# A change to a kernel

A Trainium2 kernel in raw Bass. Each change is traced through the code before it is run; then its result is given, and at the end why.

## The inputs

From the reference program:

~~~python
kernel_name = 'mk_vit_tower_cls_d1_tok_img1024_r4_2eb281'
~~~

The reference program's inputs, by name, type and shape:

~~~text
x: float32 [16, 3, 256, 256]
cls_tok: float32 [1, 1, 256]
L0_attn_in_proj_w: float32 [768, 256]
L0_attn_in_proj_b: float32 [768]
L0_attn_out_w: float32 [256, 256]
L0_attn_out_b: float32 [256]
L0_ffn_w1: float32 [1024, 256]
L0_ffn_conv_w: float32 [1024, 1, 3]
L0_ffn_conv_b: float32 [1024]
L0_ffn_w2: float32 [256, 1024]
~~~

## The kernel

This version passes the check below. Parts that the changes do not touch are left out, as marked.

~~~python
from contextlib import ExitStack
import concourse.bass as bass
from concourse import mybir
ALU = mybir.AluOpType
ACT = mybir.ActivationFunctionType
AX = mybir.AxisListType.X
F32 = mybir.dt.float32
F16 = mybir.dt.float16
BF16 = mybir.dt.bfloat16
I32 = mybir.dt.int32
P = 128
B, CH, H, W = 16, 3, 256, 256
D = 256
S = H + 1
TOPK = 27
SCALE_SLOTS = ((), (), (0, 1), (2, 3), (4, 5, 6), (7,), (8,), (), (9, 10), (11, 12, 13), (14, 15), ())
# ... lines 17 to 20 left out
GB = 4
GROUPS = B // GB
BLK = P // GB
ROWS = H // BLK
ROW9 = ROWS + 1
# ... lines 26 to 30 left out
FF = 1024
FT = FF // P
DT = D // P
# ... lines 34 to 36 left out
ROUND = 1.5 * 2.0 ** 23
TINY = 1e-36
EPS = 1e-5
C_IDENT, C_IOTA, C_MEAN, C_MEANC, C_ONES = 0, 128, 256, 384, 512
# ... lines 41 to 44 left out
def constants():
# ... lines 46 to 51 left out
    same = (p[:, None] // BLK == q[None] // SLOTS) & (q[None] % SLOTS == SLOTS - 1)
    c[:, C_MEAN:C_MEAN + P] = same
    c[:, C_MEANC:C_MEANC + P] = same & (p[:, None] % BLK == 0)
# ... lines 55 to 60 left out
    c[:, C_COL + K_FIRST] = p % BLK == 0
    c[:, C_COL + K_EPS] = EPS
    return c
class Chain:
    def __init__(self, eng, sem, base=0, lag=0):
        self.eng, self.sem, self.base, self.lag, self.n = eng, sem, base, lag, 0
# ... lines 67 to 73 left out
    def row(self, f):
        if f == 1:
            self.all()
def tower_kernel(nc, x, cls_tok, w_in, b_qk, b_v, w_out, b_out, w1, conv_w, conv_b, w2, const, out):
# ... lines 78 to 84 left out
    with ExitStack() as ctx:
        def sb(name, shape, dt=F32):
            return ctx.enter_context(nc.sbuf_tensor(name, shape, dt))
        def sem(name):
            return ctx.enter_context(nc.semaphore(name))
        banks = [ctx.enter_context(nc.psum_tensor(f"bank{i}", [P, 512], F32)) for i in range(8)]
        cst = sb("cst", [P, C_WIDTH])
        ident = cst[:, C_IDENT:C_IDENT + P]
        iota = cst[:, C_IOTA:C_IOTA + P]
        ones = cst[:, C_ONES:C_ONES + P]
# ... lines 95 to 108 stand in the diff
        bo_row = sb("bo_row", [P, D])
        cw = sb("cw", [P, FT, 3])
        cb = sb("cb", [P, FT])
        alpha = sb("alpha", [P, 2])
        e9 = sb("e9", [P, ROW9])
        small = sb("small", [P, 16, ROW9])
        small2 = sb("small2", [P, 3, ROW9])
        token = sb("token", [P, 8, ROW9])
        onehot = sb("onehot", [P, ROW9, P])
        onehotT = sb("onehotT", [P, ROW9, P])[:, :, :]
        slot9 = sb("slot9", [P, ROW9])
        xT = sb("xT", [P, DT, GB, S])
        topk = sb("topk", [GB, 6, S])
        best = sb("best", [GB, 4, 8])
        cnt = sb("cnt", [GB, 2])
        clsslot = sb("clsslot", [GB, BLK])
        red = sb("red", [P, ROW9, 30])
        def arena(name, words):
            mem, used = sb(name, [P, words]), [0]
            def take(n):
                used[0] += n
                assert used[0] <= words, (name, used)
                return mem[:, used[0] - n:used[0]]
            def again():
                used[0] = 0
            return take, again
        take, again = arena("arena1", 18 * CH * W)
        tmp = [[take(CH * W).rearrange("p (c w) -> p c w", c=CH) for _ in range(7)] for _ in range(2)]
        edge = take(4 * CH * W).rearrange("p (r c w) -> p r c w", r=4, c=CH)
# ... lines 138 to 144 stand in the diff
        stage, stage2 = take(FT * D), take(FT * D)
        again()
        y8 = take(ROWS * D).rearrange("p (r w) -> p r w", w=D)
        qtokT = take(DT * P).rearrange("p (t n) -> p t n", t=DT)
        qT = take(DT * P).rearrange("p (t n) -> p t n", t=DT)
        onecls = take(P)
        kT = take(2 * DT * S).rearrange("p (f t n) -> p f t n", f=2, t=DT)
        V = take(2 * 2 * D).rearrange("p (f t n) -> p f t n", f=2, t=2)
        qbd = take(DT * HEADS_HALF * SLOTS).rearrange("p (t h q) -> p t h q", t=DT, q=SLOTS)
        attn = take(4 * S).rearrange("p (g n) -> p g n", g=4)
        attnT = take(2 * 2 * 2 * P).rearrange("p (f t n) -> p f t n", f=2, t=2)
        attnT2 = take(2 * 2 * P).rearrange("p (f n) -> p f n", f=2)
        ctxm = take(DT * HEADS_HALF * SLOTS).rearrange("p (t h q) -> p t h q", t=DT, q=SLOTS)
        ctxT = take(DT * P).rearrange("p (t n) -> p t n", t=DT)
        osel = qtokT.rearrange("p t n -> p (t n)")
        sm = take(4 * 4).rearrange("p (k g) -> p k g", k=4)
        again()
        f4 = take(FT * ROW9 * P).rearrange("p (t j b r) -> p t j b r", t=FT, j=ROW9, b=GB)
        def fq_tile(t):
            room = f4[:, t - 1, :, :, :].rearrange("p j b r -> p (j b r)") if t else xT.rearrange("p t b n -> p (t b n)")
            return room[:, 0:ROW9 * P // 2].bitcast(BF16)
        gpad = sb("gpad", [P, 4, S + 2])
        ydw = xT.rearrange("p t b n -> p (t b) n")
# ... lines 168 to 178 stand in the diff
            elif t < 7:
                room, first = onehotT.rearrange("p r n -> p (r n)"), 4
            else:
                room, first = wout.rearrange("p t n -> p (t n)"), 7
# ... lines 183 to 195 left out
        vstep_u = sem("vstep_u"); vstep = sem("vstep"); vstep0 = sem("vstep0")
# ... lines 197 to 201 left out
        conv_psum = sem("conv_psum"); conv_taken = sem("conv_taken")
# ... lines 203 to 230 left out
        qbd_ready = sem("qbd_ready")
        score_psum = sem("score_psum"); score_max = sem("score_max")
        exps = sem("exps"); attn_ready = sem("attn_ready")
        attnT_psum = sem("attnT_psum"); attnT_taken = sem("attnT_taken")
# ... lines 235 to 242 stand in the diff
        fmax_ready = sem("fmax_ready"); fmaxT_psum = sem("fmaxT_psum"); fmaxT_taken = sem("fmaxT_taken")
        diag2_ready = sem("diag2_ready"); row2_psum = sem("row2_psum"); row2_taken = sem("row2_taken")
        fq_ready = sem("fq_ready"); o_psum = sem("o_psum"); o_taken = sem("o_taken")
        out_ready = sem("out_ready"); out_done = sem("out_done")
        A0, A1, B0, B1, C0, C1, T0, T1 = banks
        def load_images(queue, g, batches=range(GB)):
            for b in batches:
                lo = b * BLK
                body = x[bass.ds((g * GB + b) * CH, CH), :, :].rearrange("c (p r) w -> p c r w", r=ROWS)
                for c in range(CH):
                    queue.dma_start(img[lo:lo + BLK, c, 1:ROWS + 1, 1:W + 1], body[:, c]).then_inc(img_in, 16)
                queue.dma_start(img[lo + 1:lo + BLK, :, 0, 1:W + 1],
                                body[0:BLK - 1, :, ROWS - 1, :]).then_inc(img_in, 16)
                queue.dma_start(img[lo:lo + BLK - 1, :, ROWS + 1, 1:W + 1],
                                body[1:BLK, :, 0, :]).then_inc(img_in, 16)
        block = ctx.enter_context(nc.Block())
        @block.sync
        def _(sp):
# ... lines 261 to 264 left out
            sp.dma_start(h9[:, ROWS, :], cls_tok[0:1, :].to_broadcast([P, D])).then_inc(const_in, 16)
# ... lines 266 to 273 left out
            sp.dma_start(bv_row[:, :], b_v[0:1, :].to_broadcast([P, D])).then_inc(const_in, 16)
            sp.dma_start(bo_row[:, :], b_out[0:1, :].to_broadcast([P, D])).then_inc(const_in, 16)
            sp.dma_start(cw[:, :, :], conv_w).then_inc(const_in, 16)
            sp.dma_start(cb[:, :], conv_b).then_inc(const_in, 16)
            def group(g, first=False, last=False):
# ... lines 279 to 284 left out
                if first:
                    sp.wait_ge(e_ready, 1)
                    sp.dma_start(ec_dram, e9[0:1, ROWS:ROW9]).then_inc(e_out, 16)
                    sp.wait_ge(e_out, 16)
                    sp.dma_start(topk[:, 0, 0:1], ec_dram.to_broadcast([GB, 1])).then_inc(erow_in, 16)
# ... lines 290 to 292 left out
                sp.dma_start(topk[:, 0, 1:S], e_dram.rearrange("(b r) j -> b (r j)", b=GB)).then_inc(erow_in, 16)
# ... lines 294 to 296 left out
                sp.dma_start(s_dram.rearrange("(b r) j -> b (r j)", b=GB), topk[:, 4, 1:S]).then_inc(slots_out, 16)
# ... lines 298 to 302 left out
                sp.dma_start(slot9[:, ROWS:ROW9], c_dram).then_inc(slot9_in, 16)
            def store(g):
                sp.wait_ge(out_ready, g + 1)
                for b in range(GB):
                    sp.dma_start(out[bass.ds(g * GB + b, 1), 1:S, :].rearrange("o (p r) d -> (o p) r d", r=ROWS),
                                 out9[b * BLK:(b + 1) * BLK, 0:ROWS, :]).then_inc(out_done, 16)
                sp.dma_start(out[bass.ds(g * GB, GB), 0, :], out9[0:P:BLK, ROWS, :]).then_inc(out_done, 16)
# ... lines 310 to 323 left out
        def _(dve):
# ... lines 325 to 329 left out
            def bc(a, n):
                return a.unsqueeze(2).to_broadcast([a.shape[0], a.shape[1], n])
            def hi(out_, in_):
                return v.tensor_scalar(out_.bitcast(I32), in_.bitcast(I32), HI_MASK, None, ALU.bitwise_and)
            def tt(o, a, b, op):
                return v.tensor_tensor(o, a, b, op)
# ... lines 336 to 354 left out
            def exact_root(step, val, o, n_root, ready=None):
                rows = val.shape[1]
# ... lines 357 to 420 left out
            def magnitude_rows(g, i, slot):
# ... lines 422 to 432 left out
                for f in F:
                    gy = tmp[f][1]
                    u.row(f)
                    tt(gy, gy, px(2 * i + f + 2, 2), ALU.subtract).then_inc(gy_ready, 1)
# ... lines 437 to 493 left out
                for f in F:
                    a, b, mx, mn, mh, ml, t = tmp[f]
                    u.row(f)
                    stt(b, b, -QGRID, t, ALU.add, ALU.subtract).then_inc(ratio, 1)
                slot(3)
                for f in F:
                    a, b, mx, uu = tmp[f][0:4]
                    dve.wait_ge(rgrid, n2 + f + 1)
                    stt(a, uu, -RGRID, b, ALU.add, ALU.subtract).then_inc(resid, 1)
# ... lines 503 to 511 left out
                for f in F:
                    a, b, mx, uu, hsq, lsq, t = tmp[f]
                    u.row(f)
# ... lines 515 to 521 left out
                for f in F:
                    rsq, b = tmp[f][0:2]
                    dve.wait_ge(root16sq, n2 + f + 1)
                    u(tt(rsq, b, rsq, ALU.subtract))
# ... lines 526 to 531 left out
                for f in F:
                    s1, xp = tmp[f][5:7]
                    u.row(f)
                    tt(xp, s1, sh16[:, f], ALU.subtract).then_inc(rstep, 1)
# ... lines 536 to 539 left out
                for f in F:
                    rsq, x1 = tmp[f][0], tmp[f][4]
                    u(tt(rsq, rsq, x1, ALU.subtract))
                slot(7)
                for f in F:
                    rsq, xsq = tmp[f][0:2]
                    dve.wait_ge(rstepsq, n2 + f + 1)
                    u(tt(rsq, rsq, xsq, ALU.subtract))
# ... lines 548 to 560 left out
                for f in F:
                    rsq, t = tmp[f][0], tmp[f][6]
                    u(tt(h9[:, bass.ds(2 * i + f, 1), :].rearrange("p o w -> p (o w)"), t[:, 0, :], rsq[:, 2, :], ALU.add))
                u.all()
                dve.wait_ge(edge_moved, n2 + 2)
# ... lines 566 to 573 stand in the diff
                    for i in conv:
                        t = i % FT
                        yd, gp = (ydw, ydw_odd)[i // FT][:, t, :], gpad[:, i % 4, tap:tap + S]
                        if tap == 0:
# ... lines 578 to 586 left out
                                ins.then_inc(y_conv, 1)
                            else:
                                w(ins)
                for i in scale:
# ... lines 591 to 608 stand in the diff
                                       f4[:, :, :, bass.ds(b, 1), :].rearrange("p t j o r -> p j (o r) t"), AX, ALU.max,
                                       apply_absolute_value=True)
            def ffn_quantize(step, gf, batches, meanwhile_1, meanwhile_2):
                am, sc, dq = small2[:, 0, :], small2[:, 1, :], small2[:, 2, :]
                for b in batches:
                    ins = hidden_maxima(gf, b)
                ins.then_inc(fmax_ready, 1)
                meanwhile_1()
                for k in range(3):
                    dve.wait_ge(fmaxT_psum, gf * 3 + k + 1)
                    bank = (T0, T1, C0)[k]
                    nr = (4, 4, 1)[k]
                    v.tensor_reduce(am[:, 4 * k:4 * k + nr], bank[:, 0:nr * P].rearrange("p (r n) -> p r n", n=P),
                                    AX, ALU.max).then_inc(fmaxT_taken, 1)
                dve.wait_ge(fmaxT_taken, gf * 3 + 3)
# ... lines 624 to 626 left out
                step(v.tensor_scalar(dq, am, alpha[:, 1:2], None, ALU.mult))
                tt(onehot[:, :, :], ident.unsqueeze(1).to_broadcast([P, ROW9, P]), bc(sc, P), ALU.mult).then_inc(diag2_ready, 1)
                meanwhile_2()
                dve.wait_ge(row2_taken, gf * 3 + 3)
                u = Chain(dve, vquant, gf * QUANT_STEPS, lag=1)
                f3 = f4.rearrange("p t j b r -> p t (j b r)")
                for t in range(FT + 1):
                    if t < FT:
                        u(tt(f3[:, t, :], f3[:, t, :], s2B.rearrange("p j b r -> p (j b r)"), ALU.mult))
                    else:
                        u.all()
                    if t > 0:
                        if t > 1:
                            dve.wait_ge(fq_ready, gf * FT + t - 1)
                        v.tensor_scalar(fq_tile(t - 1), f3[:, t - 1, :], ROUND, ROUND,
                                        ALU.add, ALU.subtract).then_inc(fq_ready, 1)
                assert u.n == QUANT_STEPS, u.n
            def ffn_result(step, gf):
                dq = small2[:, 2, :]
                for k in range(5):
                    dve.wait_ge(o_psum, gf * 5 + k + 1)
                    r0, r1 = 2 * k, min(2 * k + 2, ROW9)
                    for r in range(r0, r1):
                        ins = stt(out9[:, r, :], (A0, A1, C0, C1, B0)[k][:, (r - r0) * D:(r - r0 + 1) * D],
                                  dq[:, r:r + 1], out9[:, r, :], ALU.mult, ALU.add)
                    ins.then_inc(o_taken, 1)
                dve.wait_ge(o_taken, gf * 5 + 5)
                v.memset(small[:, 15, 0:1], 0.0).then_inc(out_ready, 1)
                dve.wait_ge(out_ready, gf + 1)
                settle()
            ones_row = topk[:, 5, :]
            def select(step, g):
# ... lines 659 to 680 left out
                v.tensor_copy(clsslot[:, :], slot[:, 0:1].to_broadcast([GB, BLK])).then_inc(slots_ready, 1)
# ... lines 682 to 685 left out
            def selected_tokens(step, g):
                dve.wait_ge(qtok_psum, g + 1)
                v.tensor_copy(qtokT, C0[:, 0:DT * P].rearrange("p (t n) -> p t n", t=DT)).then_inc(qtok_taken, 1)
            def values(step, g, b):
                dve.wait_ge(v_psum, g * GB + b + 1)
                tt(V[:, b % 2], B0[:, :].rearrange("p (t n) -> p t n", t=2),
                   bv_row[:, :].unsqueeze(1).to_broadcast([P, 2, D]), ALU.add).then_inc(v_taken, 1)
            def queries(step, g, b):
# ... lines 694 to 697 left out
                for t in range(DT):
                    ins = tt(qbd[:, t, :, :],
                             qT[:, t, b * SLOTS:(b + 1) * SLOTS].unsqueeze(1).to_broadcast([P, HEADS_HALF, SLOTS]),
                             bc(mask_h, SLOTS), ALU.mult)
                ins.then_inc(qbd_ready, 1)
            def score_maxima(step, g, b):
                nb = g * GB + b
                for hg in range(4):
                    dve.wait_ge(score_psum, nb * 4 + hg + 1)
                    ins = v.tensor_reduce(sm[:, 0, hg:hg + 1], (C0, C1, T0, T1)[hg][:, 0:S], AX, ALU.max, negate=True)
# ... lines 708 to 715 left out
            def context(step, g, b):
                nb = g * GB + b
                for t in range(DT):
                    dve.wait_ge(ctx_psum, nb * 2 + t + 1)
                    tt(ctxm[:, t, :, :], (T0, T1)[t][:, 0:HEADS_HALF * SLOTS].rearrange("p (h q) -> p h q", q=SLOTS),
                       bc(mask_h, SLOTS), ALU.mult).then_inc(ctx_taken, 1)
# ... lines 722 to 725 left out
            def attend(step, g):
                dve.wait_ge(osel_psum, g + 1)
                step(stt(osel, A0[:, 0:D], col(K_KEEP), bo_row[:, :], ALU.mult, ALU.add))
                dve.wait_ge(mean_psum, g + 1)
                stt(osel, A1[:, 0:D], 1.0 / S, osel, ALU.mult, ALU.add).then_inc(osel_ready, 1)
                for k in range(5):
                    dve.wait_ge(res_psum, g * 5 + k + 1)
                    r0, r1 = 2 * k, min(2 * k + 2, ROW9)
                    tt(out9[:, r0:r1, :], (A1, B0, B1, C0, C1)[k][:, 0:(r1 - r0) * D].rearrange("p (r n) -> p r n", n=D),
                       out9[:, r0:r1, :], ALU.add).then_inc(res_taken, 1)
                z = ln[0]
                total, nmean, sq, rms, rstd, am, sc, dq = (token[:, k, :] for k in range(8))
# ... lines 738 to 740 left out
                for row in range(ROW9):
                    ins = v.tensor_scalar(z[:, row, :], out9[:, row, :], nmean[:, row:row + 1], None, ALU.add)
# ... lines 743 to 747 left out
                step(v.tensor_scalar(am, am, 1e-5, None, ALU.max))
                step(v.reciprocal(sc, am))
                step(stt(sc, sc, 127.0, rstd, ALU.mult, ALU.mult))
                step(v.tensor_scalar(dq, am, alpha[:, 0:1], None, ALU.mult))
# ... lines 752 to 760 stand in the diff
            def first_rows(step, g):
                dve.wait_ge(img_in, g * IMG_IN + IMG_IN)
                for f in range(2):
# ... lines 764 to 801 left out
            first_rows(norm_step, 0)
            with dve.Fori(0, PAIRS) as i:
                magnitude_rows(0, i, lambda k: None)
# ... lines 805 to 811 stand in the diff
                dve.wait_ge((w1_in, w2_in)[k], 16)
                v.tensor_reduce(alpha[:, k:k + 1], raw, AX, ALU.add, apply_absolute_value=True).then_inc(wabs, 1)
            for k, (raw, dst) in enumerate(((stage, w1q), (stage2, w2q))):
                a = alpha[:, k:k + 1]
                dve.wait_ge(wsum, k + 1)
                step(v.tensor_scalar(a, (C0, C1)[k][:, 0:1], 1.0 / (FF * D), 1e-5, ALU.mult, ALU.max))
                step(v.reciprocal(small[:, 0, 0:1], a))
                step(v.tensor_scalar(raw, raw, small[:, 0, 0:1], ROUND, ALU.mult, ALU.add))
                step(v.tensor_scalar(raw, raw, ROUND, -1.0, ALU.subtract, ALU.max))
                step(v.tensor_scalar(dst.rearrange("p t n -> p (t n)"), raw, 1.0, None, ALU.min))
            step(v.tensor_scalar(alpha[:, :], alpha[:, :], 1.0 / 127.0, None, ALU.mult))
            v.memset(gpad[:, :, :], 0.0).then_inc(gpad_zero, 1)
            dve.wait_ge(gpad_zero, 1)
            norm_mean(norm_step, ROW9)
            norm_variance(norm_step, ROW9, 1)
            norm_tokens(norm_step, 0, ROW9)
            dve.wait_ge(vcls_psum, 1)
            norm_step(tt(vcls[:, :], C0[0:1, 0:D], bv_row[0:1, :], ALU.add))
            settle()
            assert norm_step.n == NORM_STEPS + 1, norm_step.n
            with dve.Fori(1, GROUPS) as g:
# ... lines 833 to 835 left out
                first_rows(norm_step, g)
                magnitude_rows(g, 0, slots_0(step, gl))
                magnitude_rows(g, 1, slots_1(step, gl))
# ... lines 839 to 845 stand in the diff
                ffn_result(step, gl)
                assert (norm_step.n, step.n) == (NORM_STEPS, G_STEPS), (norm_step.n, step.n)
            gl = GROUPS - 1
# ... lines 849 to 874 left out
        def _(act):
            s = nc.scalar
            def norm_squares(src, ready, g, rows):
                before = g * ROWS + (ROW9 - rows)
                for j in range(rows):
                    act.wait_ge(ready, before + j + 1)
                    ins = s.activation(ln[1][:, j, :], src(j), ACT.Square)
                ins.then_inc(squares, 1)
            def norm_roots(g, rows):
                act.wait_ge(root_in, g * 2 + 1)
                s.activation(small[:, 2, 0:rows], small[:, 1, 0:rows], ACT.Sqrt).then_inc(root_seed, 1)
                norm_squares(y_row, y_ready, g, rows)
                act.wait_ge(root_in, g * 2 + 2)
                s.activation(e9[:, 0:rows], small[:, 6, 0:rows], ACT.Sqrt).then_inc(root_seed, 1)
            def magnitude_rows(g, i, slot):
# ... lines 890 to 895 left out
                for f in F:
                    s.activation(edge[:, f], edge[:, 2 + f], ACT.Copy).then_inc(edge_moved, 1)
# ... lines 898 to 913 left out
                for f in F:
                    b = tmp[f][1]
                    act.wait_ge(quot, n2 + f + 1)
                    s.activation(b, b, ACT.Copy, bias=QGRID, scale=-1.0).then_inc(qgrid, 1)
                slot(2)
                for f in F:
                    b, uu = tmp[f][1], tmp[f][3]
                    act.wait_ge(ratio, n2 + f + 1)
                    s.activation(uu, b, ACT.Copy, bias=RGRID).then_inc(rgrid, 1)
# ... lines 923 to 949 left out
            def silu(gf, b, half, yd=ydw):
                fb = f4[:, :, :, bass.ds(b, 1), :].rearrange("p t j o r -> p t j (o r)")
                s.activation(fb[:, :, 0:ROWS, :], yd[:, :, 1:S].rearrange("p t (r j) -> p t j r", j=ROWS), ACT.Silu)
                s.activation(fb[:, :, ROWS, :], yd[:, :, 0:1].to_broadcast([P, FT, BLK]), ACT.Silu).then_inc(f_ready, 1)
                act.wait_ge(f_ready, gf * GB + b + 1)
# ... lines 955 to 960 stand in the diff
                for i in TAKE_SLOTS[k + 2]:
                    t = i % FT
                    act.wait_ge(conv_psum, nt + i + 1)
                    s.activation(ydw[:, t, :], (C0, C1, T0, T1)[i % 4][:, 0:S], ACT.Identity,
                                 bias=cb[:, t:t + 1]).then_inc(conv_taken, 1)
                if SILU_SLOTS[1] == k:
# ... lines 967 to 973 stand in the diff
                ins.then_inc(diagonals, 1)
            def ffn_tiles(gf, j, k):
                nt = (gf * GB + 2 * j) * FT
                for i in TILE_SLOTS[k]:
                    t = i % FT
                    act.wait_ge(gd_ready, nt + i + 1)
                    s.activation((ydw, ydw_odd)[i // FT][:, t, :], gpad[:, i % 4, 1:S + 1], ACT.Identity,
                                 scale=cw[:, t, 1:2], bias=cb[:, t:t + 1]).then_inc(mid_ready, 1)
                if k in TAIL_SILU:
                    half = TAIL_SILU.index(k)
                    act.wait_ge(y_conv, 2 * j + half + 1)
                    silu(gf, 2 * j + half, half, (ydw, ydw_odd)[half])
            def ffn_scales(gf):
                for k in range(3):
                    nr = (4, 4, 1)[k]
                    act.wait_ge(row2_psum, gf * 3 + k + 1)
                    s.activation(s2B[:, 4 * k:4 * k + nr, :, :].rearrange("p j b r -> p (j b r)"),
                                 (B0, B1, C1)[k][:, 0:nr * P], ACT.Copy).then_inc(row2_taken, 1)
            def tokens_transposed(g):
                for i in range(4):
                    t, k = i // 2, i % 2
                    act.wait_ge(yT_psum, g * 4 + i + 1)
                    if i == 0:
                        for c in range(DT):
                            s.activation(xT[:, c, :, 0:1], clsT[:, c:c + 1].unsqueeze(1).to_broadcast([P, GB, 1]), ACT.Copy)
                    s.activation(xT[:, t, :, 1 + k * P:1 + (k + 1) * P].rearrange("p b (j r) -> p b j r", j=4),
                                 (T0, T1)[i % 2][:, :].rearrange("p (j b r) -> p b j r", j=4, b=GB),
                                 ACT.Copy).then_inc(yT_taken, 1)
            def queries(g):
# ... lines 1003 to 1006 left out
                for k in range(3):
                    nr = (4, 4, 1)[k]
                    act.wait_ge(ohT_psum, g * 3 + k + 1)
                    s.activation(onehotT[:, 4 * k:4 * k + nr, :],
                                 (T0, T1, B1)[k][:, 0:nr * P].rearrange("p (r n) -> p r n", n=P),
                                 ACT.Copy).then_inc(ohT_taken, 1)
            def keys(g, b):
                for t in range(DT):
                    act.wait_ge(k_psum, (g * GB + b) * 2 + t + 1)
                    s.activation(kT[:, b % 2, t, :], (A0, A1)[t][:, 0:S], ACT.Identity,
                                 bias=bin_col[:, DT + t:DT + t + 1]).then_inc(k_taken, 1)
            def exponentials(g, b):
                act.wait_ge(score_max, g * GB + b + 1)
                for hg in range(4):
                    s.activation(attn[:, hg, :], (C0, C1, T0, T1)[hg][:, 0:S], ACT.Exp, scale=0.25,
                                 bias=sm[:, 1, hg:hg + 1], accum_out=sm[:, 2, hg:hg + 1]).then_inc(exps, 1)
            def weights_transposed(g, b):
                nb = g * GB + b
                for f in range(2):
                    act.wait_ge(attnT_psum, nb * 3 + f + 1)
                    s.activation(attnT[:, f, :, :], (C0, C1)[f][:, :].rearrange("p (t n) -> p t n", t=2),
                                 ACT.Copy).then_inc(attnT_taken, 1)
                act.wait_ge(attnT_psum, nb * 3 + 3)
                s.activation(attnT2[0:1, :, :].rearrange("p f n -> p (f n)"), B1[0:1, :], ACT.Copy).then_inc(attnT_taken, 1)
            def save_tokens(g):
                act.wait_ge(slot9_in, g * 32 + 32)
                s.activation(out9[:, :, :], h9[:, :, :], ACT.Copy).then_inc(h_saved, 1)
            def attend(g):
                total, nmean, sq, rms = (token[:, k, :] for k in range(4))
                for k in range(5):
                    act.wait_ge(res_taken, g * 5 + k + 1)
                    for row in range(2 * k, min(2 * k + 2, ROW9)):
                        ins = s.activation(ln[1][:, row, :], out9[:, row, :], ACT.Copy, accum_out=total[:, row:row + 1])
                ins.then_inc(sum2, 1)
                act.wait_ge(mean2, g + 1)
                for row in range(ROW9):
                    ins = s.activation(ln[2][:, row, :], out9[:, row, :], ACT.Square, bias=nmean[:, row:row + 1],
                                       accum_out=sq[:, row:row + 1])
# ... lines 1045 to 1071 stand in the diff
                    if k == 0: queries(g)
                    if k == 2: exponentials(g, 0)
                    if k == 3: keys(g, 1)
                    if k == 4: weights_transposed(g, 0)
# ... lines 1076 to 1092 left out
            with act.Fori(0, PAIRS) as i:
                magnitude_rows(0, i, lambda k: None)
            act.wait_ge(const_in, 16 * 6)
            norm_squares(lambda j: ln[0][:, j, :], d_ready, 0, ROW9)
            norm_roots(0, ROW9)
            for t in range(DT):
                act.wait_ge(clsT_psum, t + 1)
                s.activation(clsT[:, t:t + 1], (A0, A1)[t][:, 0:1], ACT.Copy).then_inc(clsT_taken, 1)
            tokens_transposed(0)
            with act.Fori(1, GROUPS) as g:
                gl = g - 1
                magnitude_rows(g, 0, slots_0(gl))
                magnitude_rows(g, 1, slots_1(gl))
                attend(gl)
                tap_diagonals(gl)
                with act.Fori(0, 2) as j:
                    magnitude_rows(g, 2 + j, lambda k: ffn_take(gl, j, k))
                norm_squares(lambda j: ln[0][:, j, :], d_ready, g, ROWS)
# ... lines 1111 to 1129 left out
        def _(pe):
            mm = nc.tensor.matmul
            tr = nc.tensor.transpose
            pe.wait_ge(const_in, 16 * 6)
            for k in range(2):
                pe.wait_ge(wabs, k + 1)
                mm((C0, C1)[k][:, 0:1], ones, alpha[:, k:k + 1], start=True, stop=True).then_inc(wsum, 1)
            pe.wait_ge(e_ready, 1)
            for t in range(DT):
                tr((A0, A1)[t][:, 0:P], y_row(ROWS)[:, t * P:(t + 1) * P], ident).then_inc(clsT_psum, 1)
            pe.wait_ge(weights_in, 32)
            pe.wait_ge(clsT_taken, DT)
            for k in range(DT):
                ins = mm(C0[0:1, 0:D], clsT[:, k:k + 1], win[:, k, 2 * D:3 * D], start=(k == 0), stop=(k == DT - 1))
            ins.then_inc(vcls_psum, 1)
            def feed_forward(g, convolve):
                def convolution(i):
                    nt, t = g * (GB * FT), i % FT
                    pe.wait_ge(gd_ready, nt + i + 1)
                    if i >= 4:
                        pe.wait_ge(conv_taken, nt + i - 3)
                    for k in range(3):
                        ins = mm((C0, C1, T0, T1)[i % 4][:, 0:S], diagonal(t, k), gpad[:, i % 4, k:k + S],
                                 start=(k == 0), stop=(k == 2))
# ... lines 1154 to 1161 stand in the diff
                        if i >= 4:
                            pe.wait_ge(gd_ready, g * (GB * FT) + i - 3)
                        for k in range(DT):
                            ins = mm((A0, A1, B0, B1)[i % 4][:, 0:S], w1q[:, k, t * P:(t + 1) * P], zT[:, k, b, :],
                                     start=(k == 0), stop=(k == DT - 1))
                        ins.then_inc(g_psum, 1)
# ... lines 1168 to 1173 left out
                for k in range(3):
                    for j in range((4, 4, 1)[k]):
                        ins = tr((T0, T1, C0)[k][:, j * P:(j + 1) * P],
                                 fmax[:, 4 * k + j, :, :].rearrange("p b r -> p (b r)"), ident)
                    ins.then_inc(fmaxT_psum, 1)
                pe.wait_ge(diag2_ready, g + 1)
                pe.wait_ge(gd_ready, (g + 1) * (GB * FT))
                for k in range(3):
                    for j in range((4, 4, 1)[k]):
                        ins = mm((B0, B1, C1)[k][:, j * P:(j + 1) * P], ones, onehot[:, 4 * k + j, :], start=True, stop=True)
# ... lines 1184 to 1186 left out
                for t in range(FT):
                    pe.wait_ge(fq_ready, g * FT + t + 1)
                    for k in range(5):
                        first, last = 2 * k, min(2 * k + 1, ROWS)
                        for r in range(first, last + 1):
                            ins = mm((A0, A1, C0, C1, B0)[k][:, (r % 2) * D:(r % 2 + 1) * D],
# ... lines 1193 to 1196 left out
            def transposed(g, result_taken=None):
                pe.wait_ge(e_ready, g + 1)
                pe.wait_ge(clsT_taken, 2)
                for i in range(4):
# ... lines 1201 to 1205 left out
                    for j in range(4):
                        ins = tr((T0, T1)[i % 2][:, j * P:(j + 1) * P], y_row(4 * k + j)[:, t * P:(t + 1) * P], ident)
                    ins.then_inc(yT_psum, 1)
            def keys_values(g, b):
# ... lines 1210 to 1212 left out
                for t in range(DT):
                    for k in range(DT):
                        ins = mm((A0, A1)[t][:, 0:S], win[:, k, D + t * P:D + (t + 1) * P], xT[:, k, b, :],
# ... lines 1216 to 1228 left out
            def attention(g):
# ... lines 1230 to 1233 left out
                for t in range(DT):
                    for j in range(ROW9):
                        rhs = onehot[:, j, :] if j < ROWS else onecls
                        ins = mm(C0[:, t * P:(t + 1) * P], y_row(j)[:, t * P:(t + 1) * P], rhs,
                                 start=(j == 0), stop=(j == ROWS))
                ins.then_inc(qtok_psum, 1)
                for k in range(3):
                    nr = (4, 4, 1)[k]
                    for j in range(nr):
                        ins = tr((T0, T1, B1)[k][:, j * P:(j + 1) * P], onehot[:, 4 * k + j, :], ident)
                    ins.then_inc(ohT_psum, 1)
                pe.wait_ge(qtok_taken, g + 1)
                for t in range(DT):
                    for k in range(DT):
                        ins = mm(C1[:, t * P:(t + 1) * P], win[:, k, t * P:(t + 1) * P], qtokT[:, k, :],
                                 start=(k == 0), stop=(k == DT - 1))
                ins.then_inc(q_psum, 1)
                for b in range(GB):
# ... lines 1252 to 1259 left out
                    for hg in range(4):
                        mm((C0, C1, T0, T1)[hg][:, 0:S],
# ... lines 1262 to 1267 left out
                    for f in range(2):
                        pe.wait_ge(attn_ready, nb * 4 + 2 * f + 2)
                        for m in range(2):
                            for k in range(2):
                                ins = tr((C0, C1)[f][:, (2 * m + k) * P:(2 * m + k + 1) * P],
                                         attn[:, 2 * f + k, 1 + m * P:1 + (m + 1) * P], ident)
                        ins.then_inc(attnT_psum, 1)
                    for hg in range(4):
                        ins = tr(B1[0:1, hg * P:(hg + 1) * P], attn[:, hg, 0:1], ident)
# ... lines 1277 to 1279 left out
                    for f in range(2):
                        dst = (T0, T1)[f][:, 0:2 * P]
                        for m in range(2):
                            mm(dst, V[:, b % 2, m, f * P:(f + 1) * P], attnT[:, f, m, :], start=(m == 0), stop=False)
                        mm(dst, vcls[0:1, f * P:(f + 1) * P], attnT2[0:1, f, :], start=False, stop=True).then_inc(ctx_psum, 1)
                pe.wait_ge(ctxT_ready, g * (2 * GB) + 2 * GB)
                for k in range(DT):
                    ins = mm(A0[:, 0:D], ctxT[:, k, :], wout[:, k, :], start=(k == 0), stop=(k == DT - 1))
                ins.then_inc(osel_psum, 1)
                pe.wait_ge(osel_ready, g + 1)
                for k in range(5):
                    for r in range(2 * k, min(2 * k + 2, ROW9)):
# ... lines 1292 to 1311 stand in the diff
                feed_forward(g - 1, convolve=True)
                transposed(g, g * 5)
            attention(GROUPS - 1)
            feed_forward(GROUPS - 1, convolve=False)
def build(nc, arrays):
# ... lines 1317 to 1319 left out
    out = nc.dram_tensor("out", (B, S, D), F32, kind="ExternalOutput").ap()
# ... lines 1321 to 1348 left out
~~~

## The check

Each version is built for the chip and then run in the instruction-level simulator with its race detector on. The run must end, and the outputs must be finite and agree with the reference within bounds. A version can fail by a data race, a semaphore race, a deadlock, NaN or inf, wrong values, a read of memory that it has not written, or a refusal by the build. The simulator fills memory that was never written with NaN and refuses most reads of bytes that still belong to an earlier tile.

## Change 1, to the kernel above

~~~diff
--- before.py
+++ after.py
@@ -95,14 +95,13 @@
         mask_h = cst[:, C_MASKH:C_MASKH + HEADS_HALF]
         def col(k, n=P):
             return cst[0:n, C_COL + k:C_COL + k + 1]
-        identb = sb("identb", [P, P], BF16)
         img = sb("img", [P, CH, ROWS + 2, PADW])
         h9 = sb("h9", [P, ROW9, D])
         ycls = sb("ycls", [P, 1, D])
         out9 = sb("out9", [P, ROW9, D])
         win = sb("win", [P, DT, 3 * D])[:, :, :]
         wout = sb("wout", [P, DT, D])[:, :, :]
-        w1q = sb("w1q", [P, DT, FF], BF16)
+        w1q = sb("w1q", [P, DT, FF])
         w2q = sb("w2q", [P, FT, D], BF16)
         bin_col = sb("bin_col", [P, 4])
         bv_row = sb("bv_row", [P, D])
@@ -138,7 +137,8 @@
         sh16 = sb("sh16", [P, 2, CH, W], F16)
         again()
         ln = [take(ROW9 * D).rearrange("p (r w) -> p r w", w=D) for _ in range(4)]
-        diag = take(ROW9 * P).rearrange("p (r n) -> p r n", r=ROW9)
+        fmax = take(ROW9 * P).rearrange("p (j b r) -> p j b r", j=ROW9, b=GB)
+        s2B = fmax
         again()
         ydw_odd = take(FT * S).rearrange("p (t n) -> p t n", t=FT)
         take, again = arena("arena2", FT * ROW9 * P)
@@ -168,11 +168,7 @@
         clsT = sb("clsT", [P, DT])
         vcls = sb("vcls", [1, D])
         idle = sb("idle", [P, 48])
-        rowB = sb("rowB", [P, GB, S])
-        zq = sb("zq", [P, ROW9, D], BF16)
-        fmax = zq[:, :, :].rearrange("p r d -> p (r d)").bitcast(F32).rearrange("p (j b r) -> p j b r", j=ROW9, b=GB)
-        s2B = fmax
-        zT = sb("zT", [P, DT, GB, S], BF16)
+        zT = sb("zT", [P, DT, GB, S])
         def diagonal(t, k):
             if t < 4:
                 room, first = win.rearrange("p t n -> p (t n)"), 0
@@ -235,8 +231,7 @@
         ctx_psum = sem("ctx_psum"); ctx_taken = sem("ctx_taken")
         osel_psum = sem("osel_psum"); osel_ready = sem("osel_ready")
         res_psum = sem("res_psum"); res_taken = sem("res_taken")
-        zq_ready = sem("zq_ready"); zT_psum = sem("zT_psum"); zT_taken = sem("zT_taken")
-        diag_ready = sem("diag_ready"); row_psum = sem("row_psum"); row_taken = sem("row_taken")
+        zs_ready = sem("zs_ready"); zT_psum = sem("zT_psum"); zT_taken = sem("zT_taken")
         g_psum = sem("g_psum")
         gd_ready = sem("gd_ready"); mid_ready = sem("mid_ready")
         y_conv = sem("y_conv"); f_ready = sem("f_ready")
@@ -566,8 +561,6 @@
                 settle()
                 assert u.n == U_STEPS, u.n
             def ffn_tiles(w, gf, j, k):
-                if k == 0:
-                    dve.wait_ge(row_taken, gf * 3 + 3)
                 conv, scale = TILE_SLOTS[k - 1] if k > 0 else (), TILE_SLOTS[k]
                 nt = (gf * GB + 2 * j) * FT
                 for tap in (0, 2):
@@ -591,18 +584,7 @@
                     if conv and i % 4 == conv[-1] % 4:
                         w.all()
                     dve.wait_ge(g_psum, nt + i + 1)
-                    tt(gpad[:, i % 4, 1:S + 1], (A0, A1, B0, B1)[i % 4][:, 0:S],
-                       rowB[:, bass.ds(2 * j + i // FT, 1), :].rearrange("p o n -> p (o n)"), ALU.mult).then_inc(gd_ready, 1)
-            def ffn_scale(gf, j, k):
-                if k == 0:
-                    dve.wait_ge(row_taken, gf * 3 + 3)
-                nt = (gf * GB + 2 * j) * FT
-                for i in SCALE_SLOTS[k + 2]:
-                    if i >= 4:
-                        dve.wait_ge(conv_psum, nt + i - 3)
-                    dve.wait_ge(g_psum, nt + i + 1)
-                    tt(gpad[:, i % 4, 1:S + 1], (A0, A1, B0, B1)[i % 4][:, 0:S],
-                       rowB[:, bass.ds(2 * j + i // FT, 1), :].rearrange("p o n -> p (o n)"), ALU.mult).then_inc(gd_ready, 1)
+                    v.tensor_copy(gpad[:, i % 4, 1:S + 1], (A0, A1, B0, B1)[i % 4][:, 0:S]).then_inc(gd_ready, 1)
             def hidden_maxima(gf, b):
                 dve.wait_ge(f_ready, gf * GB + b + 1)
                 return v.tensor_reduce(fmax[:, :, bass.ds(b, 1), :].rearrange("p j o r -> p j (o r)"),
@@ -752,9 +734,10 @@
                 for row in range(ROW9):
                     ins = v.tensor_scalar(z[:, row, :], z[:, row, :], sc[:, row:row + 1], ROUND, ALU.mult, ALU.add)
                 step(ins)
-                v.tensor_scalar(zq[:, :, :], z, ROUND, None, ALU.subtract).then_inc(zq_ready, 1)
-                tt(diag[:, :, :], ident.unsqueeze(1).to_broadcast([P, ROW9, P]), bc(dq, P), ALU.mult).then_inc(diag_ready, 1)
-                dve.wait_ge(zq_ready, g + 1)
+                for row in range(ROW9):
+                    ins = v.tensor_scalar(z[:, row, :], z[:, row, :], ROUND, dq[:, row:row + 1], ALU.subtract, ALU.mult)
+                ins.then_inc(zs_ready, 1)
+                dve.wait_ge(zs_ready, g + 1)
             def norm_tokens(step, g, rows, before_y=None):
                 norm_rows(step, rows, g * 2 + 1, before_y)
                 dve.wait_ge(e_ready, g + 1)
@@ -805,7 +788,6 @@
             step = Chain(dve, vstep0)
             dve.wait_ge(table_in, 16)
             dve.wait_ge(const_in, 16 * 6)
-            step(v.tensor_copy(identb[:, :], ident))
             step(v.tensor_scalar(bo_row[:, :], bo_row[:, :], col(K_KEEP), None, ALU.mult))
             step(v.memset(ones_row, 1.0))
             for k, (raw, width, dst) in enumerate(((stage, FF, w1q), (stage2, D, w2q))):
@@ -839,7 +821,7 @@
                 attend(step, gl)
                 settle()
                 with dve.Fori(0, 2) as j:
-                    magnitude_rows(g, 2 + j, lambda k: ffn_scale(gl, j, k))
+                    magnitude_rows(g, 2 + j, lambda k: None)
                 ffn_quantize(step, gl, range(GB), lambda: norm_mean(norm_step, ROWS),
                              lambda: norm_variance(norm_step, ROWS, g * 2 + 1))
                 norm_tokens(norm_step, g, ROWS, lambda: dve.wait_ge(o_psum, gl * 5 + 5))
@@ -955,6 +937,11 @@
                 s.activation(idle[:, half:half + 1], clsT[:, 0:1], ACT.Copy)
             def ffn_take(gf, j, k):
                 nt = (gf * GB + 2 * j) * FT
+                for i in SCALE_SLOTS[k + 2]:
+                    if i >= 4:
+                        act.wait_ge(conv_psum, nt + i - 3)
+                    act.wait_ge(g_psum, nt + i + 1)
+                    s.activation(gpad[:, i % 4, 1:S + 1], (A0, A1, B0, B1)[i % 4][:, 0:S], ACT.Copy).then_inc(gd_ready, 1)
                 if SILU_SLOTS[0] == k:
                     act.wait_ge(conv_taken, nt + FT)
                     silu(gf, 2 * j, 0)
@@ -967,7 +954,7 @@
                     act.wait_ge(conv_taken, nt + 2 * FT)
                     silu(gf, 2 * j + 1, 1)
             def tap_diagonals(g):
-                act.wait_ge(zT_psum, g * 3 + 3)
+                act.wait_ge(zT_psum, g * 5 + 5)
                 for t in range(FT):
                     for k in range(3):
                         ins = s.activation(diagonal(t, k), ident, ACT.Identity, scale=cw[:, t, k:k + 1])
@@ -1045,27 +1032,16 @@
                 ins.then_inc(squares2, 1)
                 act.wait_ge(squares2, g + 1)
                 s.activation(rms, sq, ACT.Sqrt, scale=1.0 / D, bias=col(K_EPS)).then_inc(root2, 1)
-                for k in range(3):
-                    act.wait_ge(zT_psum, g * 3 + k + 1)
-                    if k < 2:
-                        ins = s.activation(zT[:, k, :, 1:S].rearrange("p b (r j) -> p j b r", j=ROWS),
-                                           (T0, T1)[k][:, :].bitcast(BF16)
-                                           .rearrange("p (j b r) -> p j b r", j=ROWS, b=GB), ACT.Copy)
-                    else:
-                        for t in range(DT):
-                            ins = s.activation(zT[:, t, :, 0:1],
-                                               A0[:, t * 64:(t + 1) * 64].bitcast(BF16)[:, 0:P:BLK].unsqueeze(2),
-                                               ACT.Copy)
-                    ins.then_inc(zT_taken, 1)
-                for k in range(3):
-                    act.wait_ge(row_psum, g * 3 + k + 1)
-                    bank = (B0, B1, C0)[k]
-                    if k < 2:
-                        rows = rowB[:, :, 1:S].rearrange("p b (r j) -> p j b r", j=ROWS)[:, 4 * k:4 * k + 4]
-                        ins = s.activation(rows, bank[:, :].rearrange("p (j b r) -> p j b r", j=4, b=GB), ACT.Copy)
-                    else:
-                        ins = s.activation(rowB[:, :, 0:1], bank[:, 0:P:BLK].unsqueeze(2), ACT.Copy)
-                    ins.then_inc(row_taken, 1)
+                for i in range(4):
+                    t, k = i // 2, i % 2
+                    act.wait_ge(zT_psum, g * 5 + i + 1)
+                    s.activation(zT[:, t, :, 1:S].rearrange("p b (r j) -> p j b r", j=ROWS)[:, 4 * k:4 * k + 4],
+                                 (T0, T1, B0, B1)[i][:, :].rearrange("p (j b r) -> p j b r", j=4, b=GB),
+                                 ACT.Copy).then_inc(zT_taken, 1)
+                act.wait_ge(zT_psum, g * 5 + 5)
+                for t in range(DT):
+                    ins = s.activation(zT[:, t, :, 0:1], A0[:, t * P:(t + 1) * P:BLK].unsqueeze(2), ACT.Copy)
+                ins.then_inc(zT_taken, 1)
             def slots_0(g):
                 def slot(k):
                     if k == -2: keys(g, 0)
@@ -1154,8 +1130,7 @@
                     ins.then_inc(conv_psum, 1)
                 if convolve:
                     pe.wait_ge(diagonals, g + 1)
-                pe.wait_ge(zT_taken, g * 3 + 3)
-                pe.wait_ge(row_taken, g * 3 + 3)
+                pe.wait_ge(zT_taken, g * 5 + 5)
                 for b in range(GB):
                     for t in range(FT):
                         i = b * FT + t
@@ -1292,20 +1267,15 @@
                         ins = mm((A1, B0, B1, C0, C1)[k][:, (r % 2) * D:(r % 2 + 1) * D], onehotT[:, r, :], osel,
                                  start=True, stop=True)
                     ins.then_inc(res_psum, 1)
-                pe.wait_ge(zq_ready, g + 1)
-                for t in range(DT):
-                    for j in range(ROWS):
-                        ins = tr((T0, T1)[t][:, j * 64:(j + 1) * 64].bitcast(BF16), zq[:, j, t * P:(t + 1) * P], identb[:, :])
+                pe.wait_ge(zs_ready, g + 1)
+                for i in range(4):
+                    t, k = i // 2, i % 2
+                    for j in range(4):
+                        ins = tr((T0, T1, B0, B1)[i][:, j * P:(j + 1) * P], ln[0][:, 4 * k + j, t * P:(t + 1) * P], ident)
                     ins.then_inc(zT_psum, 1)
                 for t in range(DT):
-                    ins = tr(A0[:, t * 64:(t + 1) * 64].bitcast(BF16), zq[:, ROWS, t * P:(t + 1) * P], identb[:, :])
+                    ins = tr(A0[:, t * P:(t + 1) * P], ln[0][:, ROWS, t * P:(t + 1) * P], ident)
                 ins.then_inc(zT_psum, 1)
-                pe.wait_ge(diag_ready, g + 1)
-                pe.wait_ge(res_taken, g * 5 + 5)
-                for k in range(3):
-                    for j in range((4, 4, 1)[k]):
-                        ins = mm((B0, B1, C0)[k][:, j * P:(j + 1) * P], ones, diag[:, 4 * k + j, :], start=True, stop=True)
-                    ins.then_inc(row_psum, 1)
             transposed(0)
             with pe.Fori(1, GROUPS) as g:
                 attention(g - 1)
~~~

### Trace

1. The diff, in order.
 - `identb` goes. `w1q` becomes F32, `[P, 2, 1024]`.
 - `diag` in arena1 gives its words to `fmax`/`s2B`.
 - `rowB` and `zq` go; `zT` becomes F32.
 - `zs_ready` replaces `zq_ready`; the `diag_ready`, `row_psum` and `row_taken` semaphores go.
 - DVE `ffn_tiles` loses its `row_taken` wait, and its scale multiply becomes `tensor_copy`. DVE `ffn_scale` goes.
 - `attend` on DVE now writes `(z - ROUND) * dq` in place in `ln[0]`, nine rows, then waits on `zs_ready`.
 - The setup copy of `identb` goes. The DVE loop passes `lambda k: None`.
 - ACT `ffn_take` gains the PSUM to `gpad` copies. `tap_diagonals` waits for `zT_psum` at `g * 5 + 5`.
 - ACT evacuates zT in five increments.
 - PE `feed_forward` waits only for `zT_taken` at `g * 3 + 3` changed to `g * 5 + 5`. PE transposes `ln[0]` with `ident` into T0, T1, B0, B1, A0, and the row broadcast matmuls go.

2. Space. Added: `w1q` 4096 B and `zT` 2*4*257*2 = 4112 B per partition. Removed: `identb` 256, `rowB` 4112, `zq` 9*256*2 = 4608. The net is -768 B. Arena1 takes 4*2304 + 1152 = 10368 words as before, under 13824.

3. Values. Does the dequantised token keep the result? Formerly the integer product was scaled per token after the matmul; now each token is scaled before it, in fp32, with `w1q` fp32 as well. The sum is linear in the token, so only rounding changes. The rounding step is `step(ins)` before the new in-place pass, so each row is read after it lands. `tensor_scalar` with an immediate and a `[P,1]` column is legal. `small2` and `alpha` keep their use, and `dq` is still written before the read.

4. Transpose types. `ln[0]`, `ident` and the banks are all F32. Each of the T0, T1, B0, B1 transposes fills 4*128 = 512 words, exactly one bank; A0 takes 256. Index check: i=2 gives t=1, k=0, bank B0, and ACT reads `(T0, T1, B0, B1)[2]` into `zT[:, 1]`, rows 0..3. These agree.

5. Banks. Are B0 and B1 free when PE writes them? The residual reads `(A1, B0, B1, C0, C1)` end with `res_taken`; ACT waits for all five before `sum2`, and DVE reaches `zs_ready` only through the later mean and root chain. A0 was read by the `osel` step before `osel_ready`. The first `feed_forward` matmul into A0 waits for `zT_taken` = 5 in group 0, and ACT posts 4 + 1. Counts for group 2: 2*5 + 5 = 15, also posted. Closed.

6. `fmax`/`s2B` in arena1, words 9216..10367. ACT and DVE tmp tiles 12 and 13 (words 9216..10751) cover them. They are written by `hidden_maxima`, after the magnitude loop; `norm_variance` uses `ln`, below 9216. `ydw_odd` covers words 0..2055. `s2B` is written after `row2_psum`, which follows the `fmax` transposes on PE. No collision appears in the printed lines.

7. `gpad` copies on ACT. Index i=4 waits for `conv_psum` at nt+1, the convolution that read slot 0. Could the single queue deadlock? Convolution i >= 4 needs `conv_taken` at nt+i-3, and both copies and takes are now ACT work. Copy 8, in `SCALE_SLOTS[6]`, needs convolution 4, hence take 0 in an earlier slot. `TAKE_SLOTS` is left out, so this stays open and is not counted as a fault.

8. Lifetime of `ln[0]`, the new PE operand. `ln[0]` is arena1 words 0..2303. After `again()` at the same base, `tmp[0][k]` is words 768k..768k+767, so `tmp[0][0]`, `tmp[0][1]` and `tmp[0][2]` lie exactly on `ln[0]` rows 0..2, 3..5 and 6..8. PE reads all nine rows: i=0 rows 0..3, i=1 rows 4..7, i=2 and i=3 the same rows at t=1, then row 8.
 Who writes those bytes next? The DVE goes from `attend(step, gl)` to `settle()` to `with dve.Fori(0, 2) as j: magnitude_rows(g, 2 + j, ...)`.

9. What holds DVE until PE has read? `attend` ends with `dve.wait_ge(zs_ready, g + 1)`. That semaphore is incremented by DVE's own last row; it proves the write landed, not the read. `zT_psum` is waited for only by ACT, in `attend` and `tap_diagonals`. `zT_taken` is waited for only by PE. The body of `settle()` is left out; it is called as an end of step chains and takes no group number, so a wait on a PE count per group is not something it could express from these arguments.

10. The waits that went with the removed blocks. `ffn_scale` at k == 0 had `dve.wait_ge(row_taken, gf * 3 + 3)`, and that count implied the earlier PE transposes were done. The version after passes `lambda k: None`, so DVE has no such wait. Before, PE read `zq`, outside arena1, so early writes to `tmp[0][0..2]` were harmless; only `diag`, on `tmp[1][5]` and `tmp[1][6]`, needed protection.

11. Does DVE really write there early? The printed line `tt(gy, gy, px(2 * i + f + 2, 2), ALU.subtract).then_inc(gy_ready, 1)` has `gy = tmp[f][1]`, and it is an early DVE step of `magnitude_rows`. For f=0 it writes words 768..1535, rows 3..5 of `ln[0]`. `u.row(f)` before it belongs to DVE's own chain, so `gy` was produced by DVE even earlier. Lines 422 to 432 are left out. Could they wait on ACT, which is held by `tap_diagonals` until `zT_psum` 5? Nothing printed shows DVE consuming an ACT product before `gy_ready`, which DVE itself posts.

12. First trip, g=1, gl=0. DVE posts `zs_ready` = 1. PE passes `pe.wait_ge(zs_ready, 1)` and begins 18 transposes. DVE passes the same count and starts row pair 2, writing `gy`. The engines run independently, ordered only by semaphores, as the Trainium skill's architecture page says. The read of `ln[0][:, 3:6, ...]`, which for t=1 comes in i=2 and i=3, is unordered with the write. Trips g=2 and g=3 repeat it. The last group, after the loop, is milder: there `ydw_odd` writes depend on `gd_ready`, which follows `g_psum` and so PE's transposes in order.

13. Weighing. Arithmetic, banks, counts and space hold. The slot order on ACT is undecided, but the `ln[0]` overwrite comes earlier: it happens right after the first `attend`, before any `ffn_take` copy matters. The forecast is a data race between PE's transpose reads of `ln[0]` and DVE's gradient writes to `tmp[0][0..2]`, with a hidden wait in lines 422 to 432 as the only escape.

Verdict before the run: it fails with a data race (chance of passing: 10 in 100).

### Result

The version failed with a data race.

~~~text
RaceCondition: Single-core race (core 0)
WRITE(arena1) without proper synchronization with prior op READ(arena1) which is PE instruction #197, but this WRITE is only synchronized with PE instructions through #193.
Prior Instruction I-4626 :  PE Matmult out=[dt.float32@bank6_set+384:[[512, 128], [1, 128]]] in=[dt.float32@cst_set:[[654, 128], [1, 128]], dt.float32@arena1_set+768:[[13824, 128], [1, 128]]] start_tensor_calc=True stop_tensor_calc=True is_transpose=True tile_size=(128, 128) tile_position=(0, 0)  update:S[zT_psum]++1
Current Instruction I-1998 : DVE TensorTensor out=[dt.float32@arena1_set+768:[[13824, 128], [1, 768]]] in=[dt.float32@img_set:R[DVE_tmp_2005][[7740, 128], [2580, 3], [1, 256]], dt.float32@arena1_set+12288:[[13824, 128], [1, 768]]] op=AluOpType.subtract  update:S[vstep_u]++1
~~~

## Trying a fix

Steps 8 to 12 found this fault. PE instruction #197 is the i=0, j=3 transpose into T0 (`bank6_set+384`), reading `ln[0]` row 3 at `arena1_set+768`. The DVE subtract overwrites 768 words there, ordered only after PE #193. DVE must wait for the fifth `zT_psum` increment of the group.

~~~diff
--- before.py
+++ after.py
@@ -739,4 +739,5 @@
                 ins.then_inc(zs_ready, 1)
                 dve.wait_ge(zs_ready, g + 1)
+                dve.wait_ge(zT_psum, g * 5 + 5)
             def norm_tokens(step, g, rows, before_y=None):
                 norm_rows(step, rows, g * 2 + 1, before_y)
~~~

PE posts four increments plus one per group, so `g * 5 + 5` covers all 18 reads of `ln[0]`. PE needs only `zs_ready`, already posted, so the new wait closes no cycle, and the next group's increments follow it through `zs_ready`. The remaining risk is the single ACT queue: copy 8 needs convolution 4 and hence take 0, whose slot is left out. Placed at or after k=4, it would deadlock. A pass is more likely. Chance of passing: 69 in 100.

The patched version passed the check.

The pass confirms the ordering: DVE now leaves `attend` only after all five increments of the group. It also shows no deadlock in ACT's slots, which the forecast left open; the patched version was not run on a chip. The patch cures the race and gives up the overlap of DVE's next steps with the transposes. The same wait with `gl`, after `attend(step, gl)` in the loop, would spare the last group, untested.

## Why change 1 failed

The deciding rule is in the Trainium skill's architecture page: engines are ordered only by semaphores, and unsynchronised access to the same memory is a real hazard. A count that the writer posts shows that its write has landed, not that another engine has finished reading. Before the change PE read `zq`, outside `arena1`, and DVE waited for `row_taken`. A chip could transpose gradient data instead of tokens (not run).

The trace in hindsight. The forecast was right; steps 8 and 9 decided it. Step 11 quoted the later `gy_ready` line but said `gy` was produced by DVE "even earlier"; the message names a write with `vstep_u`, likely that one. Step 12 stressed the reads at t=1; the reported one is at t=0, also unordered.

Step 13 is false in "the only escape": the body of `settle()`, left out as step 9 says, was another. Step 9's reading of `settle()` was a guess, which the message bears out. Step 12's "milder" last group rests partly on left-out DVE lines. Step 7's doubt about ACT's slot order is settled for the check: the patched version keeps those copies and does not deadlock.

To carry over. When a change makes another engine read a tile in a reused arena, find the next writer of those words under every alias and check that it is ordered after the read, by the reader's count or by one that follows the read; the producer's own count does not show that.
